# A change to a kernel

A Trainium2 kernel in raw Bass. Each change is traced through the code before it is run; then its result is given, and at the end why.

## The inputs

From the reference program:

~~~python
kernel_name = 'mk_gnn_preln_d2_gnn_r8_7c23f2'
~~~

The reference program's inputs, by name, type and shape:

~~~text
x: float32 [1250, 512]
src: int32 [20000]
dst: int32 [20000]
edge_attr_64: float32 [20000, 64]
L0_gnn_eps: float32 []
L0_gnn_W1: float32 [512, 1024]
L0_gnn_b1: float32 [1024]
L0_gnn_g1: float32 [1024]
L0_gnn_be1: float32 [1024]
L0_gnn_W2: float32 [1024, 512]
L0_gnn_b2: float32 [512]
L0_gnn_g2: float32 [512]
L0_gnn_be2: float32 [512]
L1_gnn_W1: float32 [1088, 512]
L1_gnn_b1: float32 [512]
L1_gnn_W2: float32 [512, 512]
L1_gnn_b2: float32 [512]
L1_gnn_W3: float32 [1024, 512]
L1_gnn_b3: float32 [512]
L1_gnn_W4: float32 [512, 512]
L1_gnn_b4: float32 [512]
L1_gnn_gamma: float32 [512]
L1_gnn_beta: float32 [512]
~~~

## The kernel

This version passes the check below. Parts that the changes do not touch are left out, as marked.

~~~python
from contextlib import ExitStack
import concourse.bass as bass
from concourse import mybir
ALU = mybir.AluOpType
ACT = mybir.ActivationFunctionType
F32 = mybir.dt.float32
F32R = mybir.dt.float32r
I32 = mybir.dt.int32
AX = mybir.AxisListType
P = 128
NODES, DIM, HID0, EDGE_DIM = 1250, 512, 1024, 64
EDGES = 20000
NT = -(-NODES // P)
NP = NT * P
KD = DIM // P
KH = HID0 // P
GROUP = 4
RING = 4
TILES = -(-EDGES // (GROUP * RING * P)) * GROUP * RING
GROUPS = TILES // GROUP
PAIRS = TILES // 2
R_LOW, R_EXTRA, R_FIRST, R_WORK, R_WORDS = 0, 2, 3, 4, 8
# ... lines 23 to 25 left out
PW = 2 * P
BLOCKS = 4
BW = NP // BLOCKS
# ... lines 29 to 35 stand in the diff
def gnn_kernel(nc, x, src_cols, dst_cols, dst_rows, edge_attr_t, eps, cols, rows, w01, w02,
               w1, w2, w3, w4, out):
    ctx = ExitStack()
    with ctx:
        place = [nc.sbuf_base + (-nc.sbuf_base) % 64]
        def sb(name, shape, dt=F32, at=None):
            size = 4
            for n in shape[1:]:
                size *= n
            if at is None:
                at = place[0]
                place[0] += size + (-size) % 32
            return nc.alloc_sbuf_tensor_at(name, shape, dt, offset=at), at + size + (-size) % 32
        X, _ = sb("x_nodes", [P, NT, DIM])
        H, _ = sb("h_nodes", [P, NT, DIM])
        AGG, _ = sb("agg_nodes", [P, NT, DIM])
        t1_at = place[0]
        T1, _ = sb("act_t", [P, KD, NP])
        h1t_at = place[0]
        H1T, _ = sb("hidden_t", [P, KH, NP])
        WA, _ = sb("weights_a", [P, 2 * KD, DIM])
        WB, _ = sb("weights_b", [P, 2 * KD, DIM])
        W4 = WA[:, 0:KD, :]
        XWORK = WA[:, KD, 0:BW]
        W2_HI, _ = sb("w2_hi", [P, KD, DIM], F32R)
        W2_LO, _ = sb("w2_lo", [P, KD, DIM], F32R)
        WE_HI, _ = sb("we_hi", [P, DIM], F32R)
        WE_LO, _ = sb("we_lo", [P, DIM], F32R)
        B2_R, _ = sb("b2_parts", [64, DIM], F32R)
        ONES_R, _ = sb("ones", [64, P], F32R)
        ROWS, _ = sb("rows", [P, 5, DIM])
        IOTA, _ = sb("iota", [P, NP])
        IDENT, _ = sb("ident", [P, P])
        SRC, _ = sb("src", [P, TILES], I32)
        DST, _ = sb("dst", [P, TILES], I32)
        DSTF, _ = sb("dst_f", [P, TILES])
        RANGE, _ = sb("tile_range", [1, R_WORDS * PAIRS], I32)
        IDX, _ = sb("gather_index", [P, RING, 4], I32)
        ONEHOT, _ = sb("onehot", [P, 2, P])
# ... lines 75 to 84 stand in the diff
        SHIFT, _ = sb("bn_shift", [P, KH])
        EPS1, _ = sb("eps1", [P, 1])
        CONST, _ = sb("consts", [P, 2])
        assert place[0] <= nc.sbuf_usable_end, place[0] - nc.sbuf_usable_end
        ROWS0, at = sb("gather_h", [P, RING, GROUP, DIM], at=t1_at)
        HOT0, at = sb("onehot_0", [P, RING, GROUP, P], at=at)
        W2_RAW, at = sb("w2_raw", [P, KD, DIM], at=at)
        WE_RAW, at = sb("we_raw", [P, DIM], at=at)
        DROW, at = sb("dst_tiles", [PAIRS, 2, P], I32, at=at)
        RNG_T, at = sb("range_tiles", [PAIRS, R_WORDS], I32, at=at)
        assert at <= h1t_at + 4 * KH * NP
        QST, _ = sb("q_stage", [P, NT, DIM], at=h1t_at)
        GQ, at = sb("gather_q", [P, 4, DIM], at=t1_at)
        EA, at = sb("mish1_work", [P, KD, PW], at=at)
        EB, at = sb("mish2_work", [P, 2, DIM], at=at)
        HF, at = sb("h_full", [P, KD, PW], at=at)
        GP, at = sb("gather_p", [P, 4, DIM], at=at)
        H_HI, at = sb("h_hi", [P, 2, KD, PW], F32R, at=at)
        H_LO, at = sb("h_lo", [P, 2, KD, PW], F32R, at=at)
        MSG, at = sb("message", [P, 2, DIM], at=at)
        AT_RAW, at = sb("edge_attr", [P, 2, PW], at=at)
        AT_R, at = sb("edge_attr_parts", [P, 2, PW], F32R, at=at)
        assert at <= h1t_at + 4 * KH * NP
        AT2, _ = sb("agg_t", [P, KD, NP], at=h1t_at)
        UT, _ = sb("u_t", [P, KD, NP], at=h1t_at + 4 * KD * NP)
        BANKS = ctx.enter_context(nc.psum_tensor("banks", [P, 8, 512], F32))
        Z1, SEG, Z2 = BANKS[:, 0:2, :], BANKS[:, 2:4, :], BANKS[:, 4:8, :]
        Z1v = Z1[:, :, :].rearrange("p b (c e) -> p (b c) e", c=2)
        h_tab = nc.dram_tensor("h_table", [NP, DIM], F32)
        p_tab = nc.dram_tensor("p_table", [NP, DIM], F32)
        q_tab = nc.dram_tensor("q_table", [NP, DIM], F32)
        r_tab = nc.dram_tensor("range_table", [PAIRS, R_WORDS], I32)
        def sem(name):
            return ctx.enter_context(nc.semaphore(name))
        x_in, idx_in, small_in, w01_in, w02_in = (sem(n) for n in
            ("x_in", "idx_in", "small_in", "w01_in", "w02_in"))
        split_in, w1_in, w3_in, w4_in = (sem(n) for n in ("split_in", "w1_in", "w3_in", "w4_in"))
        range_out, range_in, range_ready = (sem(n) for n in ("range_out", "range_in", "range_ready"))
# ... lines 123 to 129 stand in the diff
        hot_ready, seg_done, agg_done = sem("hot_ready"), sem("seg_done"), sem("agg_done")
        xhot_ready, xseg_done, xagg_done = sem("xhot_ready"), sem("xseg_done"), sem("xagg_done")
        z0_ready = sem("z0_ready")
        tr_done, tr_moved = sem("tr_done"), sem("tr_moved")
        mm_done, mm_moved = sem("mm_done"), sem("mm_moved")
        bn_ready, bn_applied = sem("bn_ready"), sem("bn_applied")
        q_moved, pq_stored = sem("q_moved"), sem("pq_stored")
        attr_in = [sem(f"attr_in{j}") for j in range(2)]
        attr_hi, attr_ready = sem("attr_hi"), sem("attr_ready")
        z1_done, a_exp, a_cut, a_sq, a_ln, a_r, h_full, h_hi, h_lo = ([sem(f"{n}_{h}") for h in range(2)] for n in
            ("z1_done", "a_exp", "a_cut", "a_sq", "a_ln", "a_r", "h_full", "h_hi", "h_lo"))
        z2_done = sem("z2_done")
        b_exp, b_cut, b_sq, b_ln, b_r, msg_ready = (sem(n) for n in
            ("b_exp", "b_cut", "b_sq", "b_ln", "b_r", "msg_ready"))
        u_bias, u_exp, u_cut, u_sq, u_ln, u_r, u_ready = (sem(n) for n in
            ("u_bias", "u_exp", "u_cut", "u_sq", "u_ln", "u_r", "u_ready"))
        y_done, y_moved, out_ready, out_stored = (sem(n) for n in
            ("y_done", "y_moved", "out_ready", "out_stored"))
        block = ctx.enter_context(nc.Block())
        def pair_range(s, word, n):
            return RANGE[0:1, bass.ds(R_WORDS * s + word, n)]
        TR_Z0, TR_R2, TR_H2, TR_AGG = (NT * n for n in range(4))
        TR_H3 = 4 * NT
        SUMS0, SUMS1 = 1, TILES + 2
        MM_1 = 0
# ... lines 155 to 164 stand in the diff
            sp.dma_start(EPS1[:, :], eps.partition_broadcast(P)).then_inc(small_in, 16)
            sp.dma_start(ROWS[:, :, :], rows.partition_broadcast(P)).then_inc(small_in, 16)
            sp.wait_ge(range_ready, 2)
            sp.dma_start(r_tab[:, :], RNG_T[:, :]).then_inc(range_out, 16)
            sp.wait_ge(range_out, 16)
            sp.dma_start(RANGE[0:1, :], r_tab.rearrange("(o s) j -> o (s j)", o=1)).then_inc(range_in, 16)
# ... lines 171 to 178 stand in the diff
            sp.wait_ge(mm_done, MM_2)
# ... lines 180 to 191 stand in the diff
                for j in range(2):
                    sp.wait_ge(attr_ready, 2 * i + j - 1)
                    sp.dma_start(AT_RAW[:, j, :], edge_attr_t[bass.ds(2 * i + j, 1), :, :]
                                 .rearrange("o p e -> (o p) e")).then_inc(attr_in[j], 16)
            for nt in range(NT):
                n = min(P, NODES - nt * P)
                sp.wait_ge(out_ready, nt + 1)
                sp.dma_start(out[nt * P:nt * P + n, :], H[0:n, nt, :]).then_inc(out_stored, 16)
            sp.wait_ge(out_stored, 16 * NT)
        @block.gpsimd
        def _(pool):
            nc.gpsimd.memset(IDENT[:, :], 0.0).then_inc(pool_const, 1)
            nc.gpsimd.iota(IOTA[:, :], [[1, NP]], base=0, channel_multiplier=0,
                           allow_small_or_imprecise_dtypes=True).then_inc(pool_const, 1)
# ... lines 206 to 228 stand in the diff
                            ROWS0[:, g, j, :], None, h_tab[:, :],
                            bass.IndirectOffsetOnAxis(ap=IDX[:, g, j:j + 1], axis=0)).then_inc(gat0[g], 16)
# ... lines 231 to 247 stand in the diff
                        nc.gpsimd.indirect_dma_start(
                            rows_at[:, 2 * j + k, :], None, tab[:, :],
                            bass.IndirectOffsetOnAxis(ap=IDX[:, j, c:c + 1], axis=0)).then_inc(gat1[j], 16)
            for j in range(2):
                gather1(0, j, True)
            with pool.Fori(1, PAIRS // 2) as i:
# ... lines 254 to 256 left out
        def _(pe):
# ... lines 258 to 285 left out
            def groups0(i, last):
                for g in range(RING):
# ... lines 288 to 291 left out
                    with pe.If(more_tiles[0] + more_tiles[1] > 0):
                        for k in range(2):
                            extra_tiles(2 * n + k, more_tiles[k], BANKS[:, GROUP * (g % 2), :],
                                        lambda j: ROWS0[:, g, bass.ds(j + 2 * k, 1), :].rearrange("p o d -> p (o d)"),
                                        SUMS0 + GROUP * n + 1)
            segment0(0, 0)
            with pe.Fori(0, GROUPS // RING - 1) as i:
                groups0(i, False)
# ... lines 300 to 308 stand in the diff
                        view = source[:, c, nt * P:(nt + 1) * P] if back else source[:, nt, c * P:(c + 1) * P]
# ... lines 310 to 317 stand in the diff
                            mm = pe.matmul(Z2[:, o % 4, 0:BW], weights(k, o), acts(k, b), start=(k == 0), stop=(k == kn - 1))
# ... lines 319 to 338 stand in the diff
                    for k in range(KD):
                        mm = pe.matmul(Z2[:, 2 * part + nt % 2, :], T1[:, k, nt * P:(nt + 1) * P],
                                       WA[:, KD * part + k, :], start=(k == 0), stop=(k == KD - 1))
                    mm.then_inc(mm_done, 1)
            pe.wait_ge(mm_moved, FREE + MM_PQ + NT)
            pe.wait_ge(q_moved, NT)
# ... lines 345 to 361 left out
            def z2(s, j, k):
                if k == 0:
                    if not isinstance(s, int) or s >= 2:
                        pe.wait_ge(msg_ready, 1 + s - 1)
                    pe.wait_ge(h_lo[0], s + 1)
                    pe.wait_ge(h_lo[1], s + 1)
                at = Z2[:, 2 * j + k, :]
                pe.matmul(at, ONES_R[:, :], B2_R[:, :], start=True, stop=False)
                for c in range(KD):
                    e = slice(k * P, (k + 1) * P)
                    pe.matmul(at, H_LO[:, j, c, e], W2_HI[:, c, :], start=False, stop=False)
                    pe.matmul(at, H_HI[:, j, c, e], W2_LO[:, c, :], start=False, stop=False)
                    mm = pe.matmul(at, H_HI[:, j, c, e], W2_HI[:, c, :], start=False, stop=(c == KD - 1))
                if k == 1:
                    mm.then_inc(z2_done, 1)
            def segment1(s):
                pe.wait_ge(msg_ready, 1 + s + 1)
                for j in range(2):
                    pe.matmul(SEG[:, j, :], ONEHOT[:, j, :], MSG[:, j, :], start=True, stop=True).then_inc(seg_done, 1)
            def extras1(s, more_tiles):
                extra_tiles(s, more_tiles, SEG[:, 0, :],
                            lambda j: MSG[:, bass.ds(j, 1), :].rearrange("p o d -> p (o d)"), SUMS1 + 2 * s + 1)
            def edge_step(s, i, j, first):
# ... lines 385 to 394 stand in the diff
            for k in range(2):
                z2(0, 0, k)
            for j in range(2):
                edge_step(2 + j, 1, j, j == 0)
            with pe.Fori(2, PAIRS // 2) as i:
# ... lines 400 to 429 stand in the diff
        def _(act):
# ... lines 431 to 439 stand in the diff
                                  SEG[:, n % 2, :].rearrange("p (c e) -> p c e", c=KD), scale).then_inc(tr_moved, 1)
                    moves[0] += 1
            def move_product(base, target, on, bias):
                with act.Fori(0, BLOCKS) as b:
                    for o in range(on):
                        act.wait_ge(mm_done, base + on * b + o + 1)
                        nc.scalar.activation(target[:, o, bass.ds(b * BW, BW)], Z2[:, o % 4, 0:BW], ACT.Identity,
# ... lines 447 to 468 stand in the diff
            nc.scalar.preload_act_table_set("natural_log_exp_and_others")
            def exp1(s, h):
# ... lines 471 to 474 left out
            def log1(s, h):
                act.wait_ge(a_sq[h], s + 1)
                nc.scalar.activation(EA[:, 2 * h:2 * h + 2, :], EA[:, 2 * h:2 * h + 2, :], ACT.Ln, bias=CONST[:, 0:1]).then_inc(a_ln[h], 1)
# ... lines 478 to 547 left out
            with act.Fori(0, BLOCKS) as b:
                for o in range(KD):
                    n = KD * b + o
                    act.wait_ge(mm_done, MM_PQ + 2 * NT + n + 1)
                    nc.scalar.activation(UT[:, o, bass.ds(b * BW, BW)], Z2[:, o, 0:BW], ACT.Identity,
                                         bias=COLS[:, CB3 + o:CB3 + o + 1]).then_inc(u_bias, 1)
# ... lines 554 to 556 left out
                    nc.scalar.activation(XWORK, XWORK, ACT.Square, bias=CONST[:, 0:1]).then_inc(u_sq, 1)
                    act.wait_ge(u_sq, n + 1)
# ... lines 559 to 565 stand in the diff
            def link(ins):
                chain[0] += 1
                ins.then_inc(dve_chain, 1)
# ... lines 569 to 608 stand in the diff
                    ins = nc.vector.bn_aggr(MV[:, o, :], BSTATS[:, o, :])
# ... lines 610 to 617 stand in the diff
                nc.vector.tensor_tensor(SHIFT[:, 0:on], COLS[:, beta:beta + on], TMP[:, 1, 0:on], ALU.subtract).then_inc(bn_ready, 1)
            low_regs = [[dve.alloc_register(f"dve_low{n}_{j}") for j in range(R_USED)] for n in range(2 * RING)]
# ... lines 620 to 624 left out
            def hot(at, tile, low):
                nc.vector.tensor_scalar(at, IOTA[:, bass.ds(low * P, P)], DSTF[:, bass.ds(tile, 1)], None,
# ... lines 627 to 630 left out
            def sums_extra(s, n, bank, added):
                more_tiles = dve.snap(low_regs[n][R_EXTRA], min_val=0, max_val=2 * NT)
                with dve.If(more_tiles > 0):
# ... lines 634 to 636 left out
                    with dve.Fori(0, more_tiles) as k:
# ... lines 638 to 640 left out
                        nt = dve.snap(past_low, min_val=0, max_val=NT - 1)
                        n_extra = dve.snap(extras)
                        dve.wait_ge(agg_done, added)
                        dve.wait_ge(xseg_done, n_extra)
                        dve.wait_ge(xagg_done, n_extra)
                        nc.vector.tensor_scalar(XHOT[:, :], IOTA[:, bass.ds(nt * P, P)], DSTF[:, bass.ds(2 * s + j, 1)],
                                                None, ALU.is_equal).then_inc(xhot_ready, 1)
                        dve.wait_ge(xseg_done, n_extra + 1)
                        a = AGG[:, bass.ds(nt, 1), :].rearrange("p o d -> p (o d)")
                        nc.vector.tensor_tensor(a, a, bank, ALU.add).then_inc(xagg_done, 1)
                        dve.reg_add(extras, extras, 1)
                    extras_written()
            def extras_written():
                extra = dve.snap(extras)
                dve.wait_ge(xagg_done, extra)
                nc.vector.memset(XHOT[:, 0:1], 0.0)
            nc.vector.memset(CONST[:, 0:1], 1.0).then_inc(dve_chain, 1)
            nc.vector.memset(B2_R[:, :].bitcast(F32), 0.0).then_inc(dve_chain, 1)
            nc.vector.memset(ONES_R[:, :].bitcast(F32), 1.0).then_inc(dve_chain, 1)
            chain[0] += 3
            nc.vector.memset(AGG[:, :, :], 0.0).then_inc(agg_done, 1)
            for n, (start, count) in enumerate(((mm_moved, FREE), (u_ready, KD), (msg_ready, 1),
                                                (xhot_ready, 1), (xseg_done, 1), (xagg_done, 1))):
# ... lines 664 to 685 stand in the diff
            nc.vector.tensor_copy(W2_HI[:, :, :], W2_RAW[:, :, :]).then_inc(dve_chain, 1)
            nc.vector.tensor_copy(WE_HI[:, :], WE_RAW[:, :]).then_inc(dve_chain, 1)
            nc.vector.tensor_copy(B2_R[0:1, :], ROWS[0:1, ROW_B2, :]).then_inc(dve_chain, 1)
            nc.vector.tensor_copy(B2_R[32:33, :], ROWS[32:33, ROW_B2, :]).then_inc(dve_chain, 1)
            nc.vector.tensor_scalar(EPS1[:, :], EPS1[:, :], 1.0, None, ALU.add).then_inc(dve_chain, 1)
            chain[0] += 5
            dve.wait_ge(dve_chain, chain[0])
            nc.vector.tensor_tensor(W2_LO[:, :, :], W2_RAW[:, :, :], W2_HI[:, :, :].bitcast(F32), ALU.subtract).then_inc(dve_chain, 1)
            nc.vector.tensor_tensor(WE_LO[:, :], WE_RAW[:, :], WE_HI[:, :].bitcast(F32), ALU.subtract).then_inc(dve_chain, 1)
# ... lines 695 to 709 left out
            def group0(n, g, ahead):
# ... lines 711 to 720 left out
                    hot0(n + 2, g2, 1)
                past = [dve.snap(low_regs[2 * g + k][R_EXTRA]) for k in range(2)]
                with dve.If(past[0] + past[1] > 0):
                    for k in range(2):
                        sums_extra(2 * n + k, 2 * g + k, BANKS[:, GROUP * (g % 2), :], SUMS0 + GROUP * (n + 1) - 1)
                add0(n, g, 3)
                if ahead:
                    hot0(n + 2, g2, 2)
                    hot0(n + 2, g2, 3)
            for g in range(2):
# ... lines 731 to 733 left out
            with dve.Fori(0, GROUPS // RING - 1) as i:
                for g in range(RING):
                    group0(RING * i + g, g, True)
# ... lines 737 to 763 stand in the diff
                low = AT_R[EDGE_DIM:P, j, :]
                nc.vector.tensor_tensor(low, AT_RAW[EDGE_DIM:P, j, :], low.bitcast(F32), ALU.subtract).then_inc(attr_ready, 1)
            def cut1(s, h):
                dve.wait_ge(a_exp[h], s + 1)
                at = EA[:, 2 * h:2 * h + 2, :]
                nc.vector.tensor_scalar(at, at, E_MAX, 1.0, ALU.min, ALU.add).then_inc(a_cut[h], 1)
            def sq1(s, h):
                dve.wait_ge(a_cut[h], s + 1)
                at = EA[:, 2 * h:2 * h + 2, :]
# ... lines 773 to 784 left out
            def cut2(s):
                dve.wait_ge(b_exp, s + 1)
                nc.vector.tensor_scalar(EB[:, :, :], EB[:, :, :], E_MAX, 1.0, ALU.min, ALU.add).then_inc(b_cut, 1)
# ... lines 788 to 790 left out
            def message(s, j):
                dve.wait_ge(b_r, s + 1)
                nc.vector.scalar_tensor_tensor(MSG[:, :, :].rearrange("p k d -> p (k d)"), EB[:, :, :].rearrange("p k d -> p (k d)"),
                                               -0.5, Z2[:, 2 * j:2 * j + 2, :].rearrange("p k d -> p (k d)"),
                                               ALU.add, ALU.mult).then_inc(msg_ready, 1)
            def sums1(s, n):
                dve.wait_ge(seg_done, TILES + 2 * (s + 1))
                for j in range(2):
                    dve.wait_ge(agg_done, SUMS1 + 2 * s + j)
                    add_sums(low_tile(n, j), SEG[:, j, :])
                sums_extra(s, n, SEG[:, 0, :], SUMS1 + 2 * (s + 1))
# ... lines 802 to 845 left out
            with dve.Fori(0, BLOCKS) as b:
                for o in range(KD):
                    n = KD * b + o
                    at = UT[:, o, bass.ds(b * BW, BW)]
                    dve.wait_ge(u_bias, n + 1)
                    dve.wait_ge(u_ready, KD + n)
                    nc.vector.tensor_scalar(XWORK, at, Z_MAX, None, ALU.min).then_inc(u_cut, 1)
                    dve.wait_ge(u_r, n + 1)
                    nc.vector.scalar_tensor_tensor(at, XWORK, -0.5, at, ALU.add, ALU.mult).then_inc(u_ready, 1)
            def wide(row):
                return ROWS[:, row:row + 1, :].broadcast_to([P, NT, DIM])
# ... lines 857 to 872 stand in the diff
    from concourse.bass_utils import run_bass_kernel_spmd
    get = lambda name: np.asarray(inputs[name])
    x = np.zeros((NP, DIM), np.float32)
    x[:NODES] = get("x")
    src = np.zeros(TILES * P, np.int32)
    src[:EDGES] = get("src")
    dst = np.full(TILES * P, NP - 1, np.int32)
# ... lines 880 to 907 left out
~~~

## The check

Each version is built for the chip and then run in the instruction-level simulator with its race detector on. The run must end, and the outputs must be finite and agree with the reference within bounds. A version can fail by a data race, a semaphore race, a deadlock, NaN or inf, wrong values, a read of memory that it has not written, or a refusal by the build. The simulator fills memory that was never written with NaN and refuses most reads of bytes that still belong to an earlier tile. The race detector takes semaphore waits and drains, with what follows from them, as order. Queue order serves between TensorE's matmuls and transposes, except in the row-tile case below; on another engine it does not order a compute instruction's write after an earlier compute instruction's read, whatever the distance. It also counts as data races, when nothing orders them, two engines on one PSUM bank and 32-partition quadrant, reads included; two matmuls from different row tiles of one tiling mode into one bank and quadrant; and two Pool instructions in which different Q7 cores both read or both write the same 16 partitions, the cores being counted from each operand's start partition. A wait on an engine's compute instruction covers its earlier compute instructions. Most reads of SBUF or PSUM bytes last written under another tensor's name are refused, padding included.

## Change 1, to the kernel above

~~~diff
--- before.py
+++ after.py
@@ -29,7 +29,9 @@
 LN_EPS = BN_EPS = 1e-5
 E_MAX = 1e9
 Z_MAX = 20.0
-BN_PIECES = [(0, 512), (512, 1024), (1024, NODES)]
+BN_PIECES = [(b * BW, min((b + 1) * BW, NODES)) for b in range(BLOCKS)]
+LN_GROUPS = [(a, min(a + 3, NT)) for a in range(0, NT, 3)]
+LG = len(LN_GROUPS)
 CB1, CG1, CBE1, CB2, CG2, CBE2, CB3 = 0, 8, 16, 24, 28, 32, 36
 NCOLS = 40
 ROW_B1, ROW_B2, ROW_B4, ROW_GAMMA, ROW_BETA = range(5)
@@ -75,10 +77,10 @@
         XHOT, _ = sb("onehot_extra", [P, P])
         COLS, _ = sb("cols", [P, NCOLS])
         STATS, _ = sb("stats", [P, NT, 6])
-        BSTATS, _ = sb("bn_stats", [P, KH, 18])
+        BSTATS, _ = sb("bn_stats", [P, KH, 6 * BLOCKS])
         MV, _ = sb("bn_mean_var", [P, KH, 2])
-        MEAN, _ = sb("mean", [P, NT])
-        VAR, _ = sb("var", [P, NT])
+        LN_MV, _ = sb("ln_mean_var", [P, NT, 2])
+        NBIAS, _ = sb("ln_bias", [P, NT])
         RSTD, _ = sb("rstd", [P, NT])
         TMP, _ = sb("tmp", [P, 5, NT])
         SCALE, _ = sb("bn_scale", [P, KH])
@@ -116,14 +118,14 @@
         r_tab = nc.dram_tensor("range_table", [PAIRS, R_WORDS], I32)
         def sem(name):
             return ctx.enter_context(nc.semaphore(name))
-        x_in, idx_in, small_in, w01_in, w02_in = (sem(n) for n in
-            ("x_in", "idx_in", "small_in", "w01_in", "w02_in"))
+        idx_in, small_in, w01_in, w02_in = (sem(n) for n in ("idx_in", "small_in", "w01_in", "w02_in"))
+        x_in = [sem(f"x_in{g}") for g in range(LG)]
         split_in, w1_in, w3_in, w4_in = (sem(n) for n in ("split_in", "w1_in", "w3_in", "w4_in"))
         range_out, range_in, range_ready = (sem(n) for n in ("range_out", "range_in", "range_ready"))
         pool_const, dve_const, dve_chain = (sem(n) for n in ("pool_const", "dve_const", "dve_chain"))
         var_ready, std_ready, h_ready, h_stored = (sem(n) for n in
             ("var_ready", "std_ready", "h_ready", "h_stored"))
-        norm_done = sem("norm_done")
+        norm_done, scale_ready, drow_in, r2_moved = (sem(n) for n in ("norm_done", "scale_ready", "drow_in", "r2_moved"))
         idx_copied = sem("idx_copied")
         gat0 = [sem(f"gathered0_{g}") for g in range(RING)]
         gat1 = [sem(f"gathered1_{j}") for j in range(2)]
@@ -148,17 +150,19 @@
         block = ctx.enter_context(nc.Block())
         def pair_range(s, word, n):
             return RANGE[0:1, bass.ds(R_WORDS * s + word, n)]
-        TR_Z0, TR_R2, TR_H2, TR_AGG = (NT * n for n in range(4))
-        TR_H3 = 4 * NT
+        TR_R2 = NT
+        MOVED_H2, MOVED_AGG, MOVED_H3 = (NT * n for n in (1, 2, 3))
         SUMS0, SUMS1 = 1, TILES + 2
         MM_1 = 0
         FREE = 4
         MM_2 = BLOCKS * KH
         MM_PQ = MM_2 + BLOCKS * KD
+        H_STORED, PQ_STORED = 16 * LG, 16 * 2 * NT
         @block.sync
         def _(sp):
-            sp.dma_start(X[:, :, :], x.rearrange("(t p) d -> p t d", p=P)).then_inc(x_in, 16)
-            sp.dma_start(DROW[:, :, :], dst_rows).then_inc(idx_in, 16)
+            sp.dma_start(DROW[:, :, :], dst_rows).then_inc(drow_in, 16)
+            for g, (a, b) in enumerate(LN_GROUPS):
+                sp.dma_start(X[:, a:b, :], x[a * P:b * P, :].rearrange("(t p) d -> p t d", p=P)).then_inc(x_in[g], 16)
             sp.dma_start(SRC[:, :], src_cols).then_inc(idx_in, 16)
             sp.dma_start(DST[:, :], dst_cols).then_inc(idx_in, 16)
             sp.dma_start(COLS[:, :], cols).then_inc(small_in, 16)
@@ -171,8 +175,9 @@
             sp.dma_start(W2_RAW[:, :, :], w2.rearrange("(k p) n -> p k n", p=P)).then_inc(split_in, 16)
             for half in range(2):
                 sp.dma_start(WE_RAW[EDGE_DIM * half:EDGE_DIM * (half + 1), :], w1[2 * DIM:, :]).then_inc(split_in, 16)
-            sp.wait_ge(h_ready, 1)
-            sp.dma_start(h_tab.rearrange("(t p) d -> p t d", p=P), H[:, :, :]).then_inc(h_stored, 16)
+            for a, b in LN_GROUPS:
+                sp.wait_ge(h_ready, b)
+                sp.dma_start(h_tab[a * P:b * P, :].rearrange("(t p) d -> p t d", p=P), H[:, a:b, :]).then_inc(h_stored, 16)
             sp.dma_start(WA[:, :, :].rearrange("p a n -> p (a n)").rearrange("p (k n) -> p k n", k=KD),
                          w01.rearrange("(k p) n -> p k n", p=P)).then_inc(w01_in, 16)
             sp.dma_start(WB[:, :, :], w02.rearrange("(k p) n -> p k n", p=P)).then_inc(w02_in, 16)
@@ -180,12 +185,13 @@
             sp.dma_start(WA[:, :, :], w1[0:2 * DIM, :].rearrange("(k p) n -> p k n", p=P)).then_inc(w1_in, 16)
             sp.wait_ge(mm_done, MM_PQ)
             sp.dma_start(WB[:, :, :], w3.rearrange("(k p) n -> p k n", p=P)).then_inc(w3_in, 16)
-            sp.wait_ge(mm_moved, FREE + MM_PQ + NT)
-            sp.dma_start(p_tab.rearrange("(t p) d -> p t d", p=P), AGG[:, :, :]).then_inc(pq_stored, 16)
-            sp.wait_ge(q_moved, NT)
-            sp.dma_start(q_tab.rearrange("(t p) d -> p t d", p=P), QST[:, :, :]).then_inc(pq_stored, 16)
+            for nt in range(NT):
+                sp.wait_ge(mm_moved, FREE + MM_PQ + nt + 1)
+                sp.dma_start(p_tab[nt * P:(nt + 1) * P, :], AGG[:, nt, :]).then_inc(pq_stored, 16)
+                sp.wait_ge(q_moved, nt + 1)
+                sp.dma_start(q_tab[nt * P:(nt + 1) * P, :], QST[:, nt, :]).then_inc(pq_stored, 16)
             sp.dma_start(W4, w4.rearrange("(k p) n -> p k n", p=P)).then_inc(w4_in, 16)
-            sp.wait_ge(pq_stored, 32)
+            sp.wait_ge(pq_stored, PQ_STORED)
             for j in range(2):
                 sp.dma_start(AT_RAW[:, j, :], edge_attr_t[j, :, :]).then_inc(attr_in[j], 16)
             with sp.Fori(1, PAIRS // 2) as i:
@@ -206,23 +212,23 @@
             pool.wait_ge(pool_const, 2)
             nc.gpsimd.affine_select(out=IDENT[:, :], in_=IDENT[:, :], compare_op=ALU.not_equal, fill=1.0,
                                     base=0, pattern=[[-1, P]], channel_multiplier=1).then_inc(pool_const, 1)
-            pool.wait_ge(idx_in, 48)
+            pool.wait_ge(idx_in, 32)
             held = [pool.alloc_register(f"pool_held{n}") for n in range(2)]
             def reached(n, value):
                 if isinstance(value, int):
                     return value
                 pool.reg_mov(held[n], value)
                 return pool.snap(held[n])
-            pool.wait_ge(h_stored, 16)
+            pool.wait_ge(h_stored, H_STORED)
             def gather0(i, first):
                 for g in range(RING):
                     n = RING * i + g
                     summed, copied = reached(0, SUMS0 + GROUP * (n - RING + 1)), reached(1, n + 1)
-                    pool.wait_ge(idx_in, 48)
+                    pool.wait_ge(idx_in, 32)
                     if not first:
                         pool.wait_ge(agg_done, summed)
                     nc.gpsimd.tensor_copy(IDX[:, g, :], SRC[:, bass.ds(GROUP * n, GROUP)]).then_inc(idx_copied, 1)
-                    pool.wait_ge(h_stored, 16)
+                    pool.wait_ge(h_stored, H_STORED)
                     pool.wait_ge(idx_copied, copied)
                     for j in range(GROUP):
                         nc.gpsimd.indirect_dma_start(
@@ -231,17 +237,17 @@
             gather0(0, True)
             with pool.Fori(1, GROUPS // RING) as i:
                 gather0(i, False)
-            pool.wait_ge(pq_stored, 32)
+            pool.wait_ge(pq_stored, PQ_STORED)
             pool.wait_ge(agg_done, SUMS0 + TILES)
             def gather1(i, j, first):
                 s = 2 * i + j
                 in_psum, copied = reached(0, s - 1), reached(1, GROUPS + 2 * (s + 1))
-                pool.wait_ge(idx_in, 48)
+                pool.wait_ge(idx_in, 32)
                 if not first:
                     pool.wait_ge(z1_done[1], in_psum)
                 nc.gpsimd.tensor_copy(IDX[:, j, 0:2], SRC[:, bass.ds(2 * s, 2)]).then_inc(idx_copied, 1)
                 nc.gpsimd.tensor_copy(IDX[:, j, 2:4], DST[:, bass.ds(2 * s, 2)]).then_inc(idx_copied, 1)
-                pool.wait_ge(pq_stored, 32)
+                pool.wait_ge(pq_stored, PQ_STORED)
                 pool.wait_ge(idx_copied, copied)
                 for k in range(2):
                     for tab, rows_at, c in ((p_tab, GP, k), (q_tab, GQ, 2 + k)):
@@ -298,20 +304,21 @@
             with pe.Fori(0, GROUPS // RING - 1) as i:
                 groups0(i, False)
             groups0(GROUPS // RING - 1, True)
-            moves = [0]
-            def transposes(source, ready, count, back=False):
-                pe.wait_ge(ready, count)
+            freed = []
+            def transposes(source, ready, count, moved, base, back=False):
                 for nt in range(NT):
-                    n = moves[0]
+                    n = len(freed)
+                    pe.wait_ge(ready, count(nt))
                     if n >= 2:
-                        pe.wait_ge(tr_moved, n - 1)
+                        pe.wait_ge(*freed[n - 2])
                     for c in range(KD):
                         view = source[:, c, nt * P:(nt + 1) * P] if back else source[:, nt, c * P:(c + 1) * P]
                         mm = pe.transpose(SEG[:, n % 2, c * P:(c + 1) * P], view, IDENT[:, :])
                     mm.then_inc(tr_done, 1)
-                    moves[0] += 1
-            def product_t(base, weights, acts, kn, on):
+                    freed.append((moved, base + nt + 1))
+            def product_t(base, weights, acts, kn, on, ready, count):
                 with pe.Fori(0, BLOCKS) as b:
+                    pe.wait_ge(ready, count(b))
                     for o in range(on):
                         pe.wait_ge(mm_moved, base + on * b + o + 1)
                         for k in range(kn):
@@ -319,20 +326,19 @@
                         mm.then_inc(mm_done, 1)
             WA0 = WA[:, :, :].rearrange("p a n -> p (a n)").rearrange("p (k n) -> p k n", k=KD)
             pe.wait_ge(pool_const, 3)
-            transposes(AGG, z0_ready, 1)
+            transposes(AGG, z0_ready, lambda nt: nt + 1, tr_moved, 0)
             pe.wait_ge(w01_in, 16)
-            pe.wait_ge(tr_moved, moves[0])
-            product_t(MM_1, lambda k, o: WA0[:, k, o * P:(o + 1) * P],
-                      lambda k, b: T1[:, k, bass.ds(b * BW, BW)], KD, KH)
+            product_t(MM_1, lambda k, o: WA0[:, k, o * P:(o + 1) * P], lambda k, b: T1[:, k, bass.ds(b * BW, BW)], KD, KH,
+                      tr_moved, lambda b: NT)
             pe.wait_ge(w02_in, 16)
-            pe.wait_ge(bn_applied, KH)
-            product_t(MM_2, lambda k, o: WB[:, k, o * P:(o + 1) * P],
-                      lambda k, b: H1T[:, k, bass.ds(b * BW, BW)], KH, KD)
-            transposes(T1, bn_applied, KH + KD, back=True)
-            transposes(H, h_ready, 2)
+            product_t(MM_2, lambda k, o: WB[:, k, o * P:(o + 1) * P], lambda k, b: H1T[:, k, bass.ds(b * BW, BW)], KH, KD,
+                      bn_applied, lambda b: KH * (b + 1))
+            transposes(T1, bn_applied, lambda nt: KH * BLOCKS + KD * (((nt + 1) * P - 1) // BW + 1),
+                       r2_moved, 0, back=True)
+            transposes(H, h_ready, lambda nt: NT + nt + 1, tr_moved, MOVED_H2)
             pe.wait_ge(w1_in, 16)
-            pe.wait_ge(tr_moved, moves[0])
             for nt in range(NT):
+                pe.wait_ge(tr_moved, MOVED_H2 + nt + 1)
                 for part, moved, base in ((0, mm_moved, FREE + MM_PQ), (1, q_moved, 0)):
                     if nt >= 2:
                         pe.wait_ge(moved, base + nt - 1)
@@ -385,10 +391,10 @@
                 if not first:
                     more_tiles = load_extra(0, s - 3)
                 z1(s, i, j)
-                z2(s - 1, 1 - j, 0)
                 if not first:
                     extras1(s - 3, more_tiles)
-                z2(s - 1, 1 - j, 1)
+                for k in range(2):
+                    z2(s - 1, 1 - j, k)
                 segment1(s - 2)
             z1(0, 0, 0)
             z1(1, 0, 1)
@@ -400,30 +406,30 @@
                 for j in range(2):
                     edge_step(2 * i + j, i, j, False)
             more_tiles = load_extra(0, PAIRS - 3)
-            z2(PAIRS - 1, 1, 0)
             extras1(PAIRS - 3, more_tiles)
-            z2(PAIRS - 1, 1, 1)
+            for k in range(2):
+                z2(PAIRS - 1, 1, k)
             for s in (PAIRS - 2, PAIRS - 1):
                 segment1(s)
                 extras1(s, load_extra(0, s))
-            transposes(AGG, agg_done, SUMS1 + TILES)
-            transposes(H, h_ready, 2)
+            transposes(AGG, agg_done, lambda nt: SUMS1 + TILES, tr_moved, MOVED_AGG)
+            transposes(H, h_ready, lambda nt: 2 * NT, tr_moved, MOVED_H3)
             pe.wait_ge(w3_in, 16)
-            pe.wait_ge(tr_moved, moves[0])
+            pe.wait_ge(tr_moved, MOVED_H3 + NT)
             with pe.Fori(0, BLOCKS) as b:
                 for o in range(KD):
-                    pe.wait_ge(u_ready, KD * (b + 1))
+                    pe.wait_ge(u_ready, KD * b + o + 1)
                     for k in range(2 * KD):
                         a = (T1 if k < KD else AT2)[:, k % KD, bass.ds(b * BW, BW)]
                         mm = pe.matmul(Z2[:, o, 0:BW], WB[:, k, o * P:(o + 1) * P], a, start=(k == 0), stop=(k == 2 * KD - 1))
                     mm.then_inc(mm_done, 1)
-            pe.wait_ge(u_ready, KD * (BLOCKS + 1))
             pe.wait_ge(w4_in, 16)
             for nt in range(NT):
+                pe.wait_ge(u_ready, KD + KD * (((nt + 1) * P - 1) // BW + 1))
                 if nt >= 2:
                     pe.wait_ge(y_moved, nt - 1)
                 for k in range(KD):
-                    mm = pe.matmul(Z2[:, nt % 2, :], UT[:, k, nt * P:(nt + 1) * P], W4[:, k, :],
+                    mm = pe.matmul(SEG[:, nt % 2, :], UT[:, k, nt * P:(nt + 1) * P], W4[:, k, :],
                                    start=(k == 0), stop=(k == KD - 1))
                 mm.then_inc(y_done, 1)
         @block.scalar
@@ -431,9 +437,20 @@
             def std(n, var, count):
                 act.wait_ge(var_ready, count)
                 nc.scalar.activation(TMP[:, 3, 0:n], var, ACT.Sqrt, bias=CONST[:, 1:2]).then_inc(std_ready, 1)
+            def normalise(target, source, func, base, done, between=lambda g: None):
+                for g, (a, b) in enumerate(LN_GROUPS):
+                    act.wait_ge(var_ready, base + g + 1)
+                    nc.scalar.activation(TMP[:, 4, a:b], LN_MV[:, a:b, 1], ACT.Sqrt, bias=CONST[:, 1:2]).then_inc(std_ready, 1)
+                    act.wait_ge(scale_ready, ln_groups[0] + 1)
+                    ln_groups[0] += 1
+                    for nt in range(a, b):
+                        nc.scalar.activation(target[:, nt, :], source[:, nt, :], func, bias=NBIAS[:, nt:nt + 1],
+                                             scale=RSTD[:, nt:nt + 1]).then_inc(done, 1)
+                    between(g)
+            ln_groups = [0]
             moves = [0]
-            def move_t(target, scale=1.0):
-                for nt in range(NT):
+            def move_t(target, scale=1.0, tiles=range(NT)):
+                for nt in tiles:
                     n = moves[0]
                     act.wait_ge(tr_done, n + 1)
                     nc.scalar.mul(target[:, :, nt * P:(nt + 1) * P],
@@ -447,22 +464,27 @@
                                              bias=COLS[:, bias + o:bias + o + 1]).then_inc(mm_moved, 1)
             def apply_bn(target, on, count):
                 act.wait_ge(bn_ready, count)
-                for o in range(on):
-                    nc.scalar.activation(target[:, o, :], target[:, o, :], ACT.Relu, bias=SHIFT[:, o:o + 1],
-                                         scale=SCALE[:, o:o + 1]).then_inc(bn_applied, 1)
+                for b in range(BLOCKS):
+                    for o in range(on):
+                        at = target[:, o, b * BW:(b + 1) * BW]
+                        nc.scalar.activation(at, at, ACT.Relu, bias=SHIFT[:, o:o + 1], scale=SCALE[:, o:o + 1]).then_inc(bn_applied, 1)
             act.wait_ge(dve_const, 1)
+            normalise(H, X, ACT.Relu, 0, h_ready)
             act.wait_ge(small_in, 48)
-            std(NT, VAR[:, :], 1)
             move_t(T1)
             move_product(MM_1, H1T, KH, CB1)
-            std(KH, MV[:, 0:KH, 1], 2)
+            std(KH, MV[:, 0:KH, 1], LG + 1)
             apply_bn(H1T, KH, 1)
             move_product(MM_2, T1, KD, CB2)
-            std(KD, MV[:, 0:KD, 1], 3)
+            std(KD, MV[:, 0:KD, 1], LG + 2)
             apply_bn(T1, KD, 2)
             moves[0] += NT
-            std(NT, VAR[:, :], 4)
-            move_t(T1)
+            act.wait_ge(h_stored, H_STORED)
+            def move_group(g):
+                if g >= 0:
+                    move_t(T1, tiles=range(*LN_GROUPS[g]))
+            normalise(H, X, ACT.Relu, LG + 2, h_ready, lambda g: move_group(g - 1))
+            move_group(LG - 1)
             for nt in range(NT):
                 act.wait_ge(mm_done, MM_PQ + 2 * nt + 1)
                 nc.scalar.copy(AGG[:, nt, :], Z2[:, nt % 2, :]).then_inc(mm_moved, 1)
@@ -559,7 +581,7 @@
                     nc.scalar.activation(XWORK, XWORK, ACT.Ln, bias=CONST[:, 0:1]).then_inc(u_ln, 1)
                     act.wait_ge(u_ln, n + 1)
                     nc.scalar.activation(XWORK, XWORK, ACT.Exp, scale=-1.0).then_inc(u_r, 1)
-            std(NT, VAR[:, :], 5)
+            normalise(AGG, AGG, ACT.Identity, 2 * LG + 2, norm_done)
         @block.vector
         def _(dve):
             chain = [0]
@@ -569,40 +591,27 @@
                 dve.wait_ge(dve_chain, chain[0])
             extras = dve.alloc_register("dve_extras")
             dve.reg_mov(extras, 1)
-            def ln_stats(source):
-                base = chain[0]
-                with dve.Fori(0, NT) as nt:
-                    nc.vector.bn_stats(STATS[:, bass.ds(nt, 1), :].rearrange("p o s -> p (o s)"),
-                                       source[:, bass.ds(nt, 1), :].rearrange("p o d -> p (o d)")).then_inc(dve_chain, 1)
-                chain[0] += NT
-                dve.wait_ge(dve_chain, chain[0])
-                even, odd = STATS[:, :, 1], STATS[:, :, 4]
-                nc.vector.tensor_tensor(TMP[:, 0, :], even, odd, ALU.add).then_inc(dve_chain, 1)
-                nc.vector.tensor_tensor(TMP[:, 1, :], even, odd, ALU.subtract).then_inc(dve_chain, 1)
-                nc.vector.tensor_tensor(TMP[:, 2, :], STATS[:, :, 2], STATS[:, :, 5], ALU.add).then_inc(dve_chain, 1)
-                chain[0] += 3
-                dve.wait_ge(dve_chain, chain[0])
-                nc.vector.tensor_scalar(MEAN[:, :], TMP[:, 0, :], 0.5, None, ALU.mult).then_inc(dve_chain, 1)
-                nc.vector.scalar_tensor_tensor(TMP[:, 4, :], TMP[:, 1, :], 0.25, TMP[:, 1, :], ALU.mult, ALU.mult).then_inc(dve_chain, 1)
-                chain[0] += 2
-                dve.wait_ge(dve_chain, chain[0])
-                nc.vector.scalar_tensor_tensor(VAR[:, :], TMP[:, 2, :], 1.0 / DIM, TMP[:, 4, :], ALU.mult, ALU.add).then_inc(var_ready, 1)
-            def ln_rstd(count):
-                dve.wait_ge(std_ready, count)
-                link(nc.vector.reciprocal(RSTD[:, :], TMP[:, 3, :]))
-            def normalise(target, source):
-                with dve.Fori(0, NT) as nt:
-                    nc.vector.tensor_scalar(target[:, bass.ds(nt, 1), :].rearrange("p o d -> p (o d)"),
-                                            source[:, bass.ds(nt, 1), :].rearrange("p o d -> p (o d)"),
-                                            MEAN[:, bass.ds(nt, 1)], RSTD[:, bass.ds(nt, 1)],
-                                            ALU.subtract, ALU.mult).then_inc(dve_chain, 1)
-                chain[0] += NT
-                dve.wait_ge(dve_chain, chain[0])
-            def batch_norm(source, on, gamma, beta, var_count, std_count):
-                for o in range(on):
-                    for k, (a, b) in enumerate(BN_PIECES):
-                        ins = nc.vector.bn_stats(BSTATS[:, o, 6 * k:6 * k + 6], source[:, o, a:b])
-                        ins.then_inc(dve_chain, 1)
+            def ln_stats(source, g):
+                a, b = LN_GROUPS[g]
+                for nt in range(a, b):
+                    nc.vector.bn_stats(STATS[:, nt, :], source[:, nt, :]).then_inc(dve_chain, 1)
+                chain[0] += b - a
+                for nt in range(a, b):
+                    dve.wait_ge(dve_chain, chain[0] - (b - 1 - nt))
+                    ins = nc.vector.bn_aggr(LN_MV[:, nt, :], STATS[:, nt, :])
+                    if nt == b - 1:
+                        ins.then_inc(var_ready, 1)
+            def ln_scale(g, count):
+                a, b = LN_GROUPS[g]
+                dve.wait_ge(std_ready, count + g + 1)
+                link(nc.vector.reciprocal(RSTD[:, a:b], TMP[:, 4, a:b]))
+                nc.vector.scalar_tensor_tensor(NBIAS[:, a:b], LN_MV[:, a:b, 0], -1.0, RSTD[:, a:b],
+                                               ALU.mult, ALU.mult).then_inc(scale_ready, 1)
+            def batch_norm(source, on, gamma, beta, base, count):
+                for b, (first, end) in enumerate(BN_PIECES):
+                    for o in range(on):
+                        dve.wait_ge(mm_moved, FREE + base + on * b + o + 1)
+                        nc.vector.bn_stats(BSTATS[:, o, 6 * b:6 * b + 6], source[:, o, first:end]).then_inc(dve_chain, 1)
                         chain[0] += 1
                 dve.wait_ge(dve_chain, chain[0])
                 for o in range(on):
@@ -610,8 +619,8 @@
                     ins.then_inc(dve_chain, 1) if o < on - 1 else ins.then_inc(var_ready, 1)
                     chain[0] += o < on - 1
                 dve.wait_ge(dve_chain, chain[0])
-                dve.wait_ge(var_ready, var_count)
-                dve.wait_ge(std_ready, std_count)
+                dve.wait_ge(var_ready, count)
+                dve.wait_ge(std_ready, count)
                 link(nc.vector.reciprocal(TMP[:, 0, 0:on], TMP[:, 3, 0:on]))
                 link(nc.vector.tensor_tensor(SCALE[:, 0:on], TMP[:, 0, 0:on], COLS[:, gamma:gamma + on], ALU.mult))
                 link(nc.vector.tensor_tensor(TMP[:, 1, 0:on], MV[:, 0:on, 0], SCALE[:, 0:on], ALU.mult))
@@ -649,11 +658,9 @@
                         a = AGG[:, bass.ds(nt, 1), :].rearrange("p o d -> p (o d)")
                         nc.vector.tensor_tensor(a, a, bank, ALU.add).then_inc(xagg_done, 1)
                         dve.reg_add(extras, extras, 1)
-                    extras_written()
-            def extras_written():
+            def wait_extras():
                 extra = dve.snap(extras)
                 dve.wait_ge(xagg_done, extra)
-                nc.vector.memset(XHOT[:, 0:1], 0.0)
             nc.vector.memset(CONST[:, 0:1], 1.0).then_inc(dve_chain, 1)
             nc.vector.memset(B2_R[:, :].bitcast(F32), 0.0).then_inc(dve_chain, 1)
             nc.vector.memset(ONES_R[:, :].bitcast(F32), 1.0).then_inc(dve_chain, 1)
@@ -664,22 +671,24 @@
                 nc.vector.memset(TMP[:, 0, n:n + 1], 0.0).then_inc(start, count)
             nc.vector.memset(CONST[:, 1:2], LN_EPS).then_inc(dve_const, 1)
             link(nc.vector.memset(RNG_T[:, :], 0))
-            dve.wait_ge(idx_in, 48)
-            nc.vector.tensor_copy(DSTF[:, :], DST[:, :]).then_inc(dve_chain, 1)
+            dve.wait_ge(drow_in, 16)
             low, high, past = RNG_T[:, R_LOW:R_LOW + 2], RNG_T[:, R_WORK:R_WORK + 2], RNG_T[:, R_WORK + 2:R_WORK + 4]
             nc.vector.tensor_reduce(low, DROW[:, :, :], AX.X, ALU.min).then_inc(dve_chain, 1)
             nc.vector.tensor_reduce(high, DROW[:, :, :], AX.X, ALU.max).then_inc(dve_chain, 1)
-            chain[0] += 3
+            chain[0] += 2
             dve.wait_ge(dve_chain, chain[0])
             link(nc.vector.tensor_scalar(RNG_T[:, :], RNG_T[:, :], P.bit_length() - 1, None, ALU.arith_shift_right))
             link(nc.vector.tensor_tensor(past, high, low, ALU.subtract))
             nc.vector.tensor_copy(RNG_T[:, R_FIRST:R_FIRST + 1], past[:, 0:1]).then_inc(range_ready, 1)
             nc.vector.tensor_tensor(RNG_T[:, R_EXTRA:R_EXTRA + 1], past[:, 0:1], past[:, 1:2], ALU.add).then_inc(range_ready, 1)
-            dve.wait_ge(x_in, 16)
-            ln_stats(X)
-            ln_rstd(1)
-            normalise(H, X)
-            nc.vector.tensor_scalar(H[:, :, :], H[:, :, :], 0.0, None, ALU.max).then_inc(h_ready, 1)
+            for g in range(LG):
+                dve.wait_ge(x_in[g], 16)
+                ln_stats(X, g)
+                if g > 0:
+                    ln_scale(g - 1, 0)
+            ln_scale(LG - 1, 0)
+            dve.wait_ge(idx_in, 32)
+            link(nc.vector.tensor_copy(DSTF[:, :], DST[:, :]))
             dve.wait_ge(split_in, 48)
             dve.wait_ge(small_in, 48)
             link(nc.vector.tensor_scalar(W2_RAW[:, :, :], W2_RAW[:, :, :], -2.0, None, ALU.mult))
@@ -723,6 +732,7 @@
                 with dve.If(past[0] + past[1] > 0):
                     for k in range(2):
                         sums_extra(2 * n + k, 2 * g + k, BANKS[:, GROUP * (g % 2), :], SUMS0 + GROUP * (n + 1) - 1)
+                wait_extras()
                 add0(n, g, 3)
                 if ahead:
                     hot0(n + 2, g2, 2)
@@ -737,27 +747,26 @@
             for g in range(RING):
                 group0(GROUPS - RING + g, g, g < RING - 2)
             dve.wait_ge(agg_done, SUMS0 + TILES)
-            nc.vector.scalar_tensor_tensor(AGG[:, :, :].rearrange("p t d -> p (t d)"), H[:, :, :].rearrange("p t d -> p (t d)"),
-                                           EPS1[:, 0:1], AGG[:, :, :].rearrange("p t d -> p (t d)"),
-                                           ALU.mult, ALU.add).then_inc(z0_ready, 1)
+            dve.wait_ge(h_ready, NT)
+            for nt in range(NT):
+                nc.vector.scalar_tensor_tensor(AGG[:, nt, :], H[:, nt, :], EPS1[:, 0:1], AGG[:, nt, :],
+                                               ALU.mult, ALU.add).then_inc(z0_ready, 1)
             link(nc.vector.tensor_tensor(X[:, :, :], X[:, :, :], H[:, :, :], ALU.add))
-            dve.wait_ge(mm_moved, FREE + MM_2)
-            batch_norm(H1T, KH, CG1, CBE1, 2, 2)
-            dve.wait_ge(mm_moved, FREE + MM_PQ)
-            batch_norm(T1, KD, CG2, CBE2, 3, 3)
-            for nt in range(NT):
-                dve.wait_ge(tr_done, TR_R2 + nt + 1)
-                nc.vector.tensor_tensor(X[:, nt, :], X[:, nt, :], SEG[:, (TR_R2 + nt) % 2, :], ALU.add).then_inc(tr_moved, 1)
-            dve.wait_ge(tr_moved, TR_R2 + NT)
-            ln_stats(X)
-            ln_rstd(4)
-            dve.wait_ge(h_stored, 16)
-            normalise(H, X)
-            nc.vector.tensor_scalar(H[:, :, :], H[:, :, :], 0.0, None, ALU.max).then_inc(h_ready, 1)
+            batch_norm(H1T, KH, CG1, CBE1, MM_1, LG + 1)
+            batch_norm(T1, KD, CG2, CBE2, MM_2, LG + 2)
+            for g, (a, b) in enumerate(LN_GROUPS):
+                for nt in range(a, b):
+                    dve.wait_ge(tr_done, TR_R2 + nt + 1)
+                    nc.vector.tensor_tensor(X[:, nt, :], X[:, nt, :], SEG[:, (TR_R2 + nt) % 2, :], ALU.add).then_inc(r2_moved, 1)
+                dve.wait_ge(r2_moved, b)
+                ln_stats(X, g)
+                if g > 0:
+                    ln_scale(g - 1, LG + 2)
+            ln_scale(LG - 1, LG + 2)
             for nt in range(NT):
                 dve.wait_ge(mm_done, MM_PQ + 2 * nt + 2)
                 nc.vector.tensor_tensor(QST[:, nt, :], Z2[:, 2 + nt % 2, :], ROWS[:, ROW_B1, :], ALU.add).then_inc(q_moved, 1)
-            dve.wait_ge(pq_stored, 32)
+            dve.wait_ge(pq_stored, PQ_STORED)
             nc.vector.memset(AGG[:, :, :], 0.0).then_inc(agg_done, 1)
             def attr_rest(s, j):
                 dve.wait_ge(attr_hi, s + 1)
@@ -794,6 +803,7 @@
                                                -0.5, Z2[:, 2 * j:2 * j + 2, :].rearrange("p k d -> p (k d)"),
                                                ALU.add, ALU.mult).then_inc(msg_ready, 1)
             def sums1(s, n):
+                wait_extras()
                 dve.wait_ge(seg_done, TILES + 2 * (s + 1))
                 for j in range(2):
                     dve.wait_ge(agg_done, SUMS1 + 2 * s + j)
@@ -854,19 +864,26 @@
                     nc.vector.scalar_tensor_tensor(at, XWORK, -0.5, at, ALU.add, ALU.mult).then_inc(u_ready, 1)
             def wide(row):
                 return ROWS[:, row:row + 1, :].broadcast_to([P, NT, DIM])
-            dve.wait_ge(tr_moved, 5 * NT)
+            dve.wait_ge(tr_moved, MOVED_H3 + NT)
             link(nc.vector.tensor_tensor(H[:, :, :], H[:, :, :], wide(ROW_B4), ALU.add))
             link(nc.vector.tensor_tensor(X[:, :, :], X[:, :, :], wide(ROW_BETA), ALU.add))
-            for nt in range(NT):
-                dve.wait_ge(y_done, nt + 1)
-                nc.vector.scalar_tensor_tensor(AGG[:, nt, :], Z2[:, nt % 2, :], -2.0, H[:, nt, :], ALU.mult, ALU.add).then_inc(y_moved, 1)
-            dve.wait_ge(y_moved, NT)
-            ln_stats(AGG)
-            ln_rstd(5)
-            normalise(AGG, AGG)
-            link(nc.vector.tensor_tensor(AGG[:, :, :], AGG[:, :, :], wide(ROW_GAMMA), ALU.mult))
-            for nt in range(NT):
-                nc.vector.tensor_tensor(H[:, nt, :], AGG[:, nt, :], X[:, nt, :], ALU.add).then_inc(out_ready, 1)
+            def finish(g):
+                a, b = LN_GROUPS[g]
+                for nt in range(a, b):
+                    dve.wait_ge(norm_done, nt + 1)
+                    link(nc.vector.tensor_tensor(AGG[:, nt, :], AGG[:, nt, :], ROWS[:, ROW_GAMMA, :], ALU.mult))
+                    nc.vector.tensor_tensor(H[:, nt, :], AGG[:, nt, :], X[:, nt, :], ALU.add).then_inc(out_ready, 1)
+            for g, (a, b) in enumerate(LN_GROUPS):
+                for nt in range(a, b):
+                    dve.wait_ge(y_done, nt + 1)
+                    nc.vector.scalar_tensor_tensor(AGG[:, nt, :], SEG[:, nt % 2, :], -2.0, H[:, nt, :], ALU.mult, ALU.add).then_inc(y_moved, 1)
+                dve.wait_ge(y_moved, b)
+                ln_stats(AGG, g)
+                if g > 0:
+                    ln_scale(g - 1, 2 * LG + 2)
+                    finish(g - 1)
+            ln_scale(LG - 1, 2 * LG + 2)
+            finish(LG - 1)
 def kernel(**inputs):
     import numpy as np
     import concourse.bacc as bacc
~~~

### Trace

1. Hunks in order.
 - BN_PIECES becomes four BW blocks; LN_GROUPS and LG are new.
 - BSTATS grows to 24 words, LN_MV and NBIAS replace MEAN and VAR.
 - x_in is split per group; scale_ready, drow_in and r2_moved are new.
 - The TR_ constants shrink to TR_R2; the MOVED_ constants, H_STORED and PQ_STORED are new.
 - SP: DROW first, X in groups, h_tab stores by group, p/q stores by tile.
 - Pool: idx_in 32, H_STORED, PQ_STORED.
 - PE: `transposes` tracks a freeing semaphore per tile; `product_t` waits per block; extras1 moves before z2; y goes to SEG.
 - ACT: `normalise`; apply_bn per block; moves interleaved by group.
 - DVE: bn_aggr LayerNorm, ln_scale, earlier batch_norm waits, `wait_extras`, per-tile z0, and `finish`.

2. Constants. NT = 10, NP = 1280, BW = 320. LN_GROUPS = (0,3),(3,6),(6,9),(9,10), so LG = 4. BN pieces are 320, 320, 320, 290, each inside one 512 limit and ending at 1250. BSTATS holds 6·4 = 24 words. Each LN row uses one 6-word record. SBUF grows by 192 + 32 bytes; the printed allocations total about 202 KB against roughly 208 KiB usable, a margin near 10 KB, so space closes.

3. Input semaphores. DROW has drow_in alone (16). SRC and DST give idx_in 32, and all printed waits ask 32, the full sum. Each x_in[g] gets one DMA. DVE takes DROW before X, so SP's `wait_ge(range_ready, 2)` is fed without needing anything later from SP. The chain count drops to 2 because the DSTF copy moved behind its own `link`. DSTF precedes the printed hot loops.

4. First LayerNorm. DVE `ln_stats(X, g)` waits for each bn_stats through dve_chain and puts var_ready on the last bn_aggr. ACT waits g+1, writes TMP[4,a:b], and increments std_ready. DVE waits g+1, links the reciprocal, and writes NBIAS with scale_ready. ACT waits scale_ready ln_groups+1: 1, 2, 3, 4. Could DVE's "stats(g) then scale(g-1)" lock against ACT? stats(g) needs only x_in[g], so no. NBIAS = -mean·rstd gives the right affine value, then Relu. CONST is covered by dve_const.

5. Counts for the later passes. var_ready: 4, then 5 and 6 by the two batch norms, then 7..10 (base LG+2 = 6), then 11..14 (base 10). std_ready matches the same counts. batch_norm's LG+1 and LG+2 agree.

6. Reuse of LN buffers. RSTD and NBIAS are overwritten in pass two; ACT's pass-one reads are covered by DVE's `wait_ge(h_ready, NT)`. Pass three follows `tr_moved, MOVED_H3 + NT`, an ACT increment later than all pass-two activations. STATS, LN_MV and TMP row 4 are covered by the var/std/scale exchange.

7. H and X. Does X = X + H overwrite X while ACT reads it? h_ready = 10 closes it. ACT's second write of H waits h_stored 64 and var_ready 7, which is after DVE's z0 and X+H reads. SP stores group b only when h_ready reaches b: 3, 6, 9, 10.

8. First two products. z0_ready gives one per tile and PE waits nt+1. T1 is fully moved at tr_moved 10. mm_moved starts at 4; DVE's bn_stats for block b, row o waits 4+8b+o+1, exactly the ACT move of that chunk. apply_bn runs b outer, so PE's `KH * (b + 1)` means 8, 16, 24, 32, block b complete. At product 2, block 0 needs mm_moved 33..36, already met; block 1 waits for ACT moves, which follow all applies. No cycle.

9. R2 transposes, T1 back: nt 0 asks 32+4, nt 2 (columns to 383) asks 32+8, nt 9 asks 32+16. SEG reuse: n=10 and 11 wait tr_moved 9 and 10; n=12 waits r2_moved 1; n=20 and 21 wait r2_moved 9 and 10; n=22 waits tr_moved 11. Each names the reader of tile n-2 in that bank, so neither a PE write nor an ACT read meets DVE's read.

10. Interleaved ACT moves as a deadlock candidate. ACT, after normalising group 1, moves group 0 and waits tr_done 21..23. Tile 1 needs r2_moved 10, so DVE must reach tile 9. DVE's path there needs std for groups 0 and 1 only, both issued before that move. DVE then waits std for group 2, which ACT issues after the move; PE needs nothing further from DVE there. T1 overwriting follows tr_done above 20, after every back transpose has finished.

11. P and Q. PE waits MOVED_H2+nt+1 per T1 tile. Stores total 20·16 = 320 = PQ_STORED, and every consumer waits for the full sum. AGG is cleared after it; QST's aliased region is reused by printed edge accesses after it. W4 loads after q_moved 10, when the last WA product is done.

12. Extras. Moving extras1(s-3) ahead of z2(s-1) needs DVE to reach sums1(s-3), fed by segment1(s-3) in step s-1; z2_done rises only at k == 1, so nothing was released by the early half. With the in-branch wait removed, `wait_extras` stands before add0(…,3) and before the next sums1. MSG reuse stays safe because the extra loop waits xseg_done n_extra+1. The last pair has no following wait_extras. Could PE transpose AGG during its extra add? extra_tiles' body is left out; the DVE wait formerly there signalled nothing to PE, so this change did not weaken that side.

13. Tail. u waits KD·b+o+1, meaning block b-1's bank o is drained by u_ready's KD start. y tile nt waits for the last block its columns touch: tile 2 needs block 1. UT is complete there. SEG is free since MOVED_H3+NT = 40 of tr_moved; bank nt%2 is guarded by y_moved nt-1. DVE's AGG write follows all AGG transposes, and H's final write follows y_moved and norm_done for that tile. finish waits norm_done nt+1, then link.

14. Weighing: every count agrees. The riskiest new access is ACT's T1 and SEG move inside the second normalisation, closed by tr_done ordering and `pe.wait_ge(*freed[n - 2])`. The residual doubt is the hidden edge-phase code. The forecast is that the check is met.

Verdict before the run: it passes the check (chance of passing: 82 in 100).

### Result

The version passed the check.

## Why change 1 passed

A near version failed with a semaphore race:

~~~text
SemaphoreRace: DVE (I-3678) waits for semaphore $100 x_in >= 16, which can be met by SP (I-107) (incremented it to 16) and also by SP (I-110) (incremented it to 64): on hardware the wait may pass after either.
~~~

From that version to this one (the hunks that bear on the fault; 10 others are left out):

~~~diff
--- before.py
+++ after.py
@@ -119,6 +119,6 @@
         def sem(name):
             return ctx.enter_context(nc.semaphore(name))
-        x_in, idx_in, small_in, w01_in, w02_in = (sem(n) for n in
-            ("x_in", "idx_in", "small_in", "w01_in", "w02_in"))
+        idx_in, small_in, w01_in, w02_in = (sem(n) for n in ("idx_in", "small_in", "w01_in", "w02_in"))
+        x_in = [sem(f"x_in{g}") for g in range(LG)]
         split_in, w1_in, w3_in, w4_in = (sem(n) for n in ("split_in", "w1_in", "w3_in", "w4_in"))
         range_out, range_in, range_ready = (sem(n) for n in ("range_out", "range_in", "range_ready"))
@@ -162,6 +162,6 @@
         def _(sp):
             sp.dma_start(DROW[:, :, :], dst_rows).then_inc(drow_in, 16)
-            for a, b in LN_GROUPS:
-                sp.dma_start(X[:, a:b, :], x[a * P:b * P, :].rearrange("(t p) d -> p t d", p=P)).then_inc(x_in, 16)
+            for g, (a, b) in enumerate(LN_GROUPS):
+                sp.dma_start(X[:, a:b, :], x[a * P:b * P, :].rearrange("(t p) d -> p t d", p=P)).then_inc(x_in[g], 16)
             sp.dma_start(SRC[:, :], src_cols).then_inc(idx_in, 16)
             sp.dma_start(DST[:, :], dst_cols).then_inc(idx_in, 16)
@@ -684,5 +683,5 @@
             nc.vector.tensor_tensor(RNG_T[:, R_EXTRA:R_EXTRA + 1], past[:, 0:1], past[:, 1:2], ALU.add).then_inc(range_ready, 1)
             for g in range(LG):
-                dve.wait_ge(x_in, 16 * (g + 1))
+                dve.wait_ge(x_in[g], 16)
                 ln_stats(X, g)
                 if g > 0:
~~~

The near version broke at the X load, which change 1 cuts into LN_GROUPS: four DMAs, with DVE starting on each piece as it arrives. Here each DMA has its own semaphore: `x_in = [sem(f"x_in{g}") for g in range(LG)]`, incremented by `.then_inc(x_in[g], 16)` and met only by `dve.wait_ge(x_in[g], 16)`. So 16 can mean only that group's data.

The near version used one `x_in` for all four and waited `16 * (g + 1)`. Its first wait, for 16, could be met by I-107 (to 16) or by I-110 (to 64), likely the first and last group's loads. The skill page on DMA gives the rule: a transfer's engines finish independently, a later DMA's early increments can fill an earlier one's count, so each in-flight slot needs its own semaphore.

Of the semaphores that several DMAs still share, `idx_in` (32), `h_stored` (`H_STORED`, 64) and `pq_stored` (`PQ_STORED`, 320) are awaited at their full sums in the printed lines.

Change 1 also gave DVE's additions `r2_moved`, where in the kernel above ACT and DVE had both raised `tr_moved`. The message does not reach that, so no run shows what it alone prevents.

On a chip. No chip run of this version is shown, and a pass in the simulator leaves that open.

The trace in hindsight. The forecast was right. Step 3 decided it: "Each x_in[g] gets one DMA", with `idx_in` awaited at its full 32; step 11 did the same for 320. Step 9's reuse counts through `freed` hold: n=12 waits `r2_moved` 1, n=22 waits `tr_moved` 11. Step 12 left the body of `extra_tiles` open and step 14 the hidden edge-phase code; the pass shows only that neither drew a report in the simulator's check, on the paths that these inputs take.

To carry over. When one DMA is split into pieces that are consumed as they land, check that each partial wait has a semaphore fed by its own piece alone; a shared one is sound only where the wait asks for the full sum, or where each increment the wait does not count is ordered after the wait or after the increments it counts.
